# A change to a kernel

A Trainium2 kernel in raw Bass. Each change is traced through the code before it is run; then its result is given, and at the end why.

## The inputs

From the reference program:

~~~python
kernel_name = 'mk_gnn_preln_d4_gnn_r16_955f91'
~~~

The reference program's inputs, by name, type and shape:

~~~text
x: float32 [6250, 128]
src: int32 [200000]
dst: int32 [200000]
edge_attr_64: float32 [200000, 64]
edge_weight: float32 [200000]
edge_weight1: float32 [200000, 1]
node_vec1: float32 [6250, 1]
L0_gnn_W1: float32 [128, 128]
L0_gnn_b1: float32 [128]
L0_gnn_W2: float32 [128, 128]
L0_gnn_b2: float32 [128]
L1_gnn_Wq: float32 [128, 128]
L1_gnn_bq: float32 [128]
L1_gnn_Wk: float32 [128, 128]
L1_gnn_bk: float32 [128]
L1_gnn_Wv: float32 [128, 128]
L1_gnn_bv: float32 [128]
L1_gnn_We: float32 [64, 8]
L1_gnn_be: float32 [8]
L1_gnn_Wc1: float32 [1, 32]
L1_gnn_bc1: float32 [32]
L1_gnn_Wc2: float32 [32, 8]
L1_gnn_bc2: float32 [8]
L1_gnn_Wd1: float32 [1, 16]
L1_gnn_bd1: float32 [16]
L1_gnn_Wd2: float32 [16, 8]
L1_gnn_bd2: float32 [8]
L1_gnn_Wo: float32 [128, 128]
L1_gnn_bo: float32 [128]
L1_gnn_gamma: float32 [128]
L1_gnn_beta: float32 [128]
L2_gnn_w_self: float32 [128, 128]
L2_gnn_b_self: float32 [128]
L2_gnn_w_neigh: float32 [128, 128]
L2_gnn_b_neigh: float32 [128]
L3_gnn_W: float32 [128, 128]
L3_gnn_b: float32 [128]
~~~

## The kernel

This version passes the check below. Parts that the changes do not touch are left out, as marked.

~~~python
from contextlib import ExitStack
import concourse.bass as bass
from concourse import mybir
F32, F32R = mybir.dt.float32, mybir.dt.float32r
F16 = mybir.dt.float16
BF16 = mybir.dt.bfloat16
I16, I32 = mybir.dt.int16, mybir.dt.int32
ALU = mybir.AluOpType
ACT = mybir.ActivationFunctionType
AX = mybir.AxisListType
P = 128
N, E, D = 6250, 200000, 128
# ... lines 13 to 19 left out
WPB = P // WN
# ... lines 21 to 75 left out
HALF = P // 2
# ... lines 77 to 83 left out
    def __call__(self, ins, by=1):
# ... lines 85 to 98 left out
        self.columns, self.groups = -(-self.windows // P), -(-visits // P)
# ... lines 100 to 106 left out
def index_loads(nc, c, src, dst, edge_weight, sb):
# ... lines 108 to 111 left out
    x.pad, x.before = c.x[:, CG:CG + 2, :].bitcast(I32), c.x[0:1, CG + 3, 0:1].bitcast(I32)
    x.s_tables = c.early_sem("ix_tables")
    nf, rest, half = (E // P) // P, E // P % P, E % P
# ... lines 115 to 128 left out
    x.tails_here = c.L.dma(sp.dma_start(x.tail_row[rest:rest + 1, nf, 0:half], dst[whole * P:E].rearrange("(p e) -> p e", e=half)))
# ... lines 130 to 151 left out
    S.dma(pool.dma_start(c.ends_d[whole:whole + 1, 0:2 * P].rearrange("a (k e) -> a k e", k=2)[:, :, half:P], x.pad[0:1, :, half:P]))
    for k, a in enumerate((dst, src)):
        S.dma(pool.dma_start(c.ends_d[whole:whole + 1, k * P:k * P + half], a[whole * P:E].rearrange("(r e) -> r e", e=half)))
# ... lines 155 to 157 left out
    for d, a, k in ((c.dst_d, dst, 0), (c.weight_d, edge_weight, 1)):
        pad = x.pad[:, k, :] if k == 0 else x.pad[:, k, :].bitcast(F32)
        S.dma(pool.dma_start(d[whole + 1:CROWS, :], pad[0:left, :]))
        S.dma(pool.dma_start(d[whole:whole + 1, half:P], pad[0:1, half:P]))
        x.padded = S.dma(pool.dma_start(d[whole:whole + 1, 0:half], a[whole * P:E].rearrange("(r e) -> r e", e=half)))
    return x
def index_tables(nc, c, x, edges):
# ... lines 165 to 172 left out
    with ExitStack() as ctx:
# ... lines 174 to 305 left out
        def read(dest, i0, n, b, t, shift, scale=None):
            wait(ve, t)
            m = min(n * P, dest.shape[1] - i0 * P)
            if scale is None:
                freed[b] = V(ve.tensor_scalar(dest[:, i0 * P:i0 * P + m], ps[:, b, 0:m], shift, None, ALU.add))
            else:
                freed[b] = V(ve.tensor_scalar(dest[:, i0 * P:i0 * P + m], ps[:, b, 0:m], scale, shift, ALU.mult, ALU.add))
        short_tables(((by_rows.firstv_i, c.firstv_d), (by_rows.reg, c.regv_d), (by_rows.place, c.placev_d), (by_nodes.firstv_i, c.first_d), (by_nodes.reg, c.reg_d), (keys.reg, c.kreg_d)))
        edges.batches(0, 4)
        before = []
# ... lines 316 to 426 left out
        self.cti, self.reg, self.headi = sb("k_cti", [P, V2G], I32), sb("k_reg", [P, V2G], I32), sb("k_headi", [P, 1], I32)
        self.row, self.ci, self.cf = sb("k_row", [P, V2G]), sb("k_ci", [P, V2G], I32), sb("k_cf", [P, V2G])
        self.head, self.prev = sb("k_head", [P, 1]), sb("k_prev", [P, V2G])
        self.low, self.high, self.tid = sb("k_low", [P, V2G], I32), sb("k_high", [P, V2G], I32), sb("k_tid", [P, V2G])
        self.rel, self.junk = room[:, 0:V2G, :], sb("k_junk", [P, NB])
        self.ends = c.kw[:].rearrange("p k n -> p (k n)").bitcast(I32)[:, 0:V2G * (2 * P + 1)].rearrange("p (i e) -> p i e", e=2 * P + 1)
        self.sel = c.kw[:].rearrange("p k n -> p (k n)").bitcast(F32)[:, V2G * (2 * P + 1):V2G * (2 * P + 1) + P // UK * P].rearrange("p (l e) -> p l e", e=P)
        self.seg, self.pen = (c.x[:, k * CG:(k + 1) * CG, :] for k in range(2))
        self.flag = c.x[:, 2 * CG:3 * CG, :].bitcast(BF16).rearrange("p i (k e) -> p k i e", k=2)
        halves = room2[:].rearrange("p i e -> p (i e)")[:, 0:V2G * P].rearrange("p (k n) -> p k n", k=2)
        self.relh, self.penh = (halves[:, k, :].bitcast(dt).rearrange("p (i e) -> p i e", e=P) for k, dt in enumerate((F16, BF16)))
    def chain(self, *ins):
        for i in ins:
            m = self.c.V(i)
        wait(self.nc.vector, m)
        return m
    def places(self):
        nc, c, chain = self.nc, self.c, self.chain
        ve, tid_i = nc.vector, self.tid_i
        chain(ve.tensor_scalar(self.low[:], tid_i[:, 0:V2G], EB - 1, None, ALU.bitwise_and), ve.tensor_scalar(self.high[:], tid_i[:, 0:V2G], 4, None, ALU.arith_shift_right))
        chain(ve.scalar_tensor_tensor(out=self.tid[:], in0=self.low[:], scalar=float(VT), in1=self.high[:], op0=ALU.mult, op1=ALU.add),
              ve.tensor_tensor(self.fv[:], self.firsts, c.iota[:, 0:NB], ALU.add))
        for i in range(V2G):
            chain(ve.tensor_scalar(self.junk[:, 0:NB - 1], self.fv[:, 1:NB], self.tid[:, i:i + 1], None, ALU.is_le, ALU.add, accum_out=self.wt[:, i:i + 1]))
        chain(ve.tensor_tensor(self.ct[:], self.tid[:], self.wt[:], ALU.subtract), ve.tensor_scalar(self.w128[:], self.wt[:], float(P), None, ALU.mult))
        chain(ve.tensor_scalar(self.ct[:], self.ct[:], 0.0, NCH - 1.0, ALU.max, ALU.min))
        self.placed = chain(ve.tensor_copy(self.cti[:], self.ct[:]))
        chain(ve.tensor_scalar(self.reg[:], self.wt[:], 3.0 * KW, None, ALU.mult), ve.tensor_scalar(self.ci[:], self.cti[:], EG - 1, None, ALU.bitwise_and), ve.tensor_scalar(self.headi[:], tid_i[:, 0:1], HEADS - 1, None, ALU.bitwise_and),
              ve.tensor_copy(self.sel[:].rearrange("p l (v h) -> p l v h", h=HEADS), c.ident[:, :].rearrange("p (l v) -> p l v", v=UK).unsqueeze(3).to_broadcast([P, P // UK, UK, HEADS])))
        chain(ve.tensor_scalar(self.cf[:], self.ci[:], 1.0 - HEADS, None, ALU.mult), ve.tensor_scalar(self.head[:], self.headi[:], float(EG), None, ALU.mult))
        self.ready = chain(ve.scalar_tensor_tensor(out=self.row[:], in0=self.ct[:], scalar=float(HEADS), in1=self.cf[:], op0=ALU.mult, op1=ALU.add))
    def gather(self):
        pool = self.nc.gpsimd
        wait(pool, self.placed)
        for i in range(V2G):
            self.got = self.c.Q.dma(pool.indirect_dma_start(out=self.ends[:, i, :], out_offset=None, in_=self.c.ends_d[:, :], in_offset=bass.IndirectOffsetOnAxis(ap=self.cti[:, i:i + 1], axis=0)))
    def sources(self):
        ve = self.nc.vector
        wait(ve, self.got)
        return self.chain(ve.tensor_copy(self.rel, self.ends[:, :, P:2 * P]))
    def rows(self, ps):
        nc, c = self.nc, self.c
        ve, pe, V, T = nc.vector, nc.tensor, c.V, c.T
        rows_of = ps[:, 0:P // UK * V2G].rearrange("p (l i) -> p l i", i=V2G)
        wait(pe, (V.sem, V.n))
        for k in range(P // UK):
            t = T(pe.matmul(rows_of[:, k, :], self.sel[:, k, :], self.row[:], start=True, stop=True))
        wait(ve, t)
        whole = NG2 * UK // P * (P // UK)
        V(ve.tensor_scalar(c.index[:, 0:whole, UK].rearrange("p (i l) -> p l i", l=P // UK), rows_of[:, :, 0:V2G - 1], self.head[:, 0:1], None, ALU.add))
        wait(pe, self.chain(ve.tensor_scalar(c.index[:, whole:NG2, UK], rows_of[:, 0:NG2 - whole, V2G - 1], self.head[:, 0:1], None, ALU.add)))
    def masks(self):
        nc, c, chain = self.nc, self.c, self.chain
        ve, pool, S = nc.vector, nc.gpsimd, c.S
        ends, rel, relh, penh, seg, pen, flag, prev = self.ends, self.rel, self.relh, self.penh, self.seg, self.pen, self.flag, self.prev
        chain(ve.tensor_tensor(prev[:], ends[:, :, 2 * P], ends[:, :, 0], ALU.is_equal),
              ve.tensor_tensor(rel, ends[:, :, 0:P], self.w128[:, :].unsqueeze(2).to_broadcast([P, V2G, P]), ALU.subtract))
        chain(ve.tensor_scalar(relh, rel, -1.0, float(P), ALU.max, ALU.min), ve.tensor_scalar(seg, rel, 0.0, P - 1.0, ALU.max, ALU.min))
        chain(ve.tensor_tensor(pen, seg, rel, ALU.is_equal), ve.tensor_tensor(flag[:, 0, :, 1:P], seg[:, :, 1:P], seg[:, :, 0:P - 1], ALU.is_equal),
              ve.scalar_tensor_tensor(out=flag[:, 0, :, 0], in0=ends[:, :, 0], scalar=0.0, in1=prev[:], op0=ALU.is_ge, op1=ALU.mult))
        chain(ve.tensor_tensor(flag[:, 0, :, 1:P], flag[:, 0, :, 1:P], pen[:, :, 1:P], ALU.mult))
        m = chain(ve.tensor_scalar(penh, pen, -1.0, -NEG, ALU.add, ALU.mult), ve.tensor_scalar(flag[:, 1, :, :], flag[:, 0, :, :], -1.0, -NEG, ALU.add, ALU.mult))
        wait(pool, m)
        full = NV2 // P
        for d, t in ((c.rel_d, relh), (c.flag_d[0], flag[:, 0, :, :]), (c.flag_d[1], flag[:, 1, :, :]), (c.pen_d, penh)):
            S.dma(pool.dma_start(d[0:full * P, :].rearrange("(i p) e -> p i e", p=P), t[:, 0:full, :]))
            S.dma(pool.dma_start(d[full * P:NV2, :], t[0:NV2 - full * P, full, :]))
        return (S.sem, S.n)
class EdgeTerms:
    def __init__(self, nc, c, a, ctx):
        self.nc, self.c, self.a = nc, c, a
        def sb(name, shape, dt=F32):
            return ctx.enter_context(nc.sbuf_tensor("et_" + name, shape, dt))
        def psum(name, n=1):
            return ctx.enter_context(nc.psum_tensor("et_" + name, [P, n * 512], F32))
        self.attr, self.attrT = sb("attr", [P, ER, EGROUPS, EG * EF]), sb("attrT", [P, 2, EPAIRS, EG * P])
        self.dist, self.hid = sb("dist", [32 + 8, ER, 2, P]), sb("hid", [P, 2, 2, 2 * P])
        self.out_e, self.out_d = sb("out_e", [P, 2, EG * P]), sb("out_d", [P, 2, 2, P])
        self.we, self.wd, self.pick = sb("we", [P, 2, 32]), sb("wd", [P, 2, HEADS, EG]), sb("pick", [32 + 8, P])
        self.we2, self.wd2, self.wd1 = sb("we2", [P, HEADS]), sb("wd2", [P, HEADS]), sb("wd1", [32 + 8, HD])
# ... lines 507 to 513 stand in the diff
    def weights(self):
        nc, c, a, sp, pool, ve = self.nc, self.c, self.a, self.nc.sync, self.nc.gpsimd, self.nc.vector
        wide = {n: nc.dram_tensor("et_wide_" + n, shape, F32, kind="Internal").ap() for n, shape in (("be", (P // HEADS, HEADS)), ("bd2", (P // (HEADS * EG), HEADS, EG)), ("bd1", (P // HD, HD)))}
        wide2 = nc.dram_tensor("et_wide_wd2", (P // HD, HD * HEADS), F32, kind="Internal").ap()
        for n in ("be", "bd1"):
            sp.dma_start(wide[n], a["L1_gnn_" + n].rearrange("(a n) -> a n", a=1).to_broadcast(list(wide[n].shape))).then_inc(self.s_wide, 16)
        with nc.allow_non_contiguous_dma(reason="a short vector"):
            for k in range(EG):
                sp.dma_start(wide["bd2"][:, :, k:k + 1], a["L1_gnn_bd2"].rearrange("(g n a) -> g n a", g=1, a=1).to_broadcast([P // (HEADS * EG), HEADS, 1])).then_inc(self.s_wide, 16)
        sp.dma_start(wide2, a["L1_gnn_Wd2"].rearrange("k h -> (k h)").rearrange("(a n) -> a n", a=1).to_broadcast([P // HD, HD * HEADS])).then_inc(self.s_wide, 16)
        for k in range(2):
            sp.dma_start(self.we2[k * EF:(k + 1) * EF, :], a["L1_gnn_We"]).then_inc(self.s_w, 16)
            sp.dma_start(self.wd1[32 * k:32 * k + 8, :], a["L1_gnn_Wd1"].to_broadcast([8, HD])).then_inc(self.s_w, 16)
        self.load(0, 0)
        sp.wait_ge(self.s_wide, 16 * 7)
        with nc.allow_non_contiguous_dma(reason="short vectors"):
            sp.dma_start(self.be[:], wide["be"].rearrange("c (n a) -> (c n) a", a=1)).then_inc(self.s_w, 16)
            sp.dma_start(self.bd1[:], wide["bd1"].rearrange("c (n a) -> (c n) a", a=1)).then_inc(self.s_w, 16)
            sp.dma_start(self.bd2[:], wide["bd2"].rearrange("g h (n a) -> (g h n) a", a=1)).then_inc(self.s_w, 16)
            sp.dma_start(self.wd2[:], wide2.rearrange("c (k h) -> (c k) h", h=HEADS)).then_inc(self.s_w, 16)
        for k in range(1, ER):
            self.load(k, k)
        pool.memset(self.we[:], 0.0).then_inc(self.s_z, 1)
        pool.iota(self.bi[:], [[0, 1]], channel_multiplier=1).then_inc(self.s_z, 1)
        ve.wait_ge(self.s_z, 2)
        ve.tensor_scalar(self.bi[:], self.bi[:], 4, None, ALU.arith_shift_right).then_inc(self.s_mk, 1)
        ve.wait_ge(self.s_mk, 1)
        ve.tensor_copy(self.b8[:], self.bi[:]).then_inc(self.s_mk, 1)
        ve.wait_ge(self.s_mk, 2)
        ve.tensor_scalar(self.mk[:], c.iota[:, 0:2 * EG], self.b8[:, 0:1], None, ALU.is_equal).then_inc(self.s_mk, 1)
        pool.wait_ge(self.s_mk, 3)
        pool.wait_ge(self.s_w, 16 * 8)
        made = 0
        for k in range(2):
            rows, low = slice(k * EF, (k + 1) * EF), slice(32 * k, 32 * k + 8)
            for g in range(2):
                pool.tensor_copy(self.we[rows, g, g * HEADS:(g + 1) * HEADS], self.we2[rows, :]).then_inc(self.s_wz, 1)
                made += 1
                pool.wait_ge(self.s_wz, made)
            pool.tensor_tensor(self.wd[:, k, :, :], self.mk[:, k * EG:(k + 1) * EG].unsqueeze(1).to_broadcast([P, HEADS, EG]), self.wd2[:, :].unsqueeze(2).to_broadcast([P, HEADS, EG]), ALU.mult).then_inc(self.s_wz, 1)
            pool.wait_ge(self.s_wz, made + 1)
            pool.tensor_tensor(self.pick[low, :].rearrange("b (c k) -> b c k", k=HD), c.ident[low, low].unsqueeze(2).to_broadcast([8, 8, HD]), self.wd1[low, :].unsqueeze(1).to_broadcast([8, 8, HD]), ALU.mult).then_inc(self.s_wz, 1)
            made += 2
            pool.wait_ge(self.s_wz, made)
    def load(self, i, slot):
        sp, a = self.nc.sync, self.a
        sp.dma_start(self.attr[:, slot, :, :], a["edge_attr_64"][bass.DynSlice(i * EC * P, EC * P), :].rearrange("(g p r) k -> p g (r k)", p=P, r=EG)).then_inc(self.s_attr[slot], 16)
        dist = a["edge_weight1"][bass.DynSlice(i * EC * P, EC * P), :].rearrange("(s g c e) a -> g c s (e a)", s=2, g=2, e=P)
        for g in range(2):
            sp.dma_start(self.dist[32 * g:32 * g + 8, slot, :, :], dist[g]).then_inc(self.s_dist[slot], 16)
    def load_last(self, slot):
        sp, a = self.nc.sync, self.a
        first = (EBATCH - 1) * EC * P
        groups = (E - first) // (EG * P)
        rest = E - first - groups * EG * P
        sp.dma_start(self.attr[:, slot, 0:groups, :], a["edge_attr_64"][first:first + groups * EG * P, :].rearrange("(g p r) k -> p g (r k)", p=P, r=EG)).then_inc(self.s_attr[slot], 16)
        sp.dma_start(self.attr[0:rest // EG, slot, groups, :], a["edge_attr_64"][E - rest:E, :].rearrange("(p r) k -> p (r k)", r=EG)).then_inc(self.s_attr[slot], 16)
        ew = a["edge_weight1"].rearrange("e a -> (e a)")
        for chunk in range(0, EC, 8):
            lo = first + chunk * P
            n = min(8, (E - lo) // P)
            low = chunk // 8 % 2 * 32
            sp.dma_start(self.dist[low:low + n, slot, chunk // 16, :], ew[lo:lo + n * P].rearrange("(c e) -> c e", e=P)).then_inc(self.s_dist[slot], 16)
            if n < 8:
                sp.dma_start(self.dist[low + n:low + n + 1, slot, chunk // 16, 0:E - lo - n * P], ew[lo + n * P:E].rearrange("(c e) -> c e", c=1)).then_inc(self.s_dist[slot], 16)
    def store(self, i, par):
        sp, d = self.nc.sync, self.c.ed_d
        sp.wait_ge(self.s_rd, i + 2)
        sp.wait_ge(self.s_re, i + 2)
        sp.dma_start(d[bass.DynSlice(i * EC * HEADS, EC * HEADS), P:2 * P].rearrange("(s p) n -> p s n", p=P), self.out_d[:, par, :, :]).then_inc(self.s_std[par], 16)
        for m in range(EPAIRS):
            n = 2 * EG * HEADS
            sp.dma_start(d[bass.DynSlice(i * EC * HEADS + m * n, n), 0:P].rearrange("(q r) n -> q r n", r=EG), self.out_e[32 * m:32 * m + 2 * HEADS, par, :].rearrange("q (r n) -> q r n", r=EG)).then_inc(self.s_ste[par], 16)
    def move(self, i, slot, first=False, ahead=True):
        sp = self.nc.sync
        if not first:
            self.store(i - 1, (slot + 1) % 2)
        sp.wait_ge(self.s_pick, i + 1)
        sp.wait_ge(self.s_tr, EPAIRS * i + EPAIRS)
        if ahead:
            self.load(i + ER, slot)
    def moves(self, lo, hi):
        if lo == 0:
            for k in range(ER):
                self.move(k, k, first=k == 0)
            lo = ER
        if hi > lo:
            with self.nc.sync.Fori(lo // ER, hi // ER) as i:
                for k in range(ER):
                    self.move(ER * i + k, k)
    def last_moves(self):
        sp, n = self.nc.sync, EBATCH
        self.store(n - ER - 2, 1)
        sp.wait_ge(self.s_pick, n - ER)
        sp.wait_ge(self.s_tr, EPAIRS * (n - ER))
        self.load_last(0)
        for k in range(1, ER):
            self.move(n - 1 - ER + k, k, ahead=False)
        self.store(n - 2, 1)
        self.store(n - 1, 0)
        for par in range(2):
            turns = len(range(par, n, 2))
            sp.wait_ge(self.s_ste[par], 16 * EPAIRS * turns + 1)
            sp.wait_ge(self.s_std[par], 16 * turns + 1)
    def scalar(self):
        act = self.nc.scalar
        act.wait_ge(self.s_w, 16 * 8)
        for q in self.s_ste + self.s_std:
            act.sem_inc(q, 1)
        def hidden(i, par):
            act.wait_ge(self.s_pick, i + 1)
            act.wait_ge(self.s_dmm, i + 1)
            act.activation(self.hid[:, par, :, :], self.ps_h[:].rearrange("p (g n) -> p g n", g=2)[:, :, 0:2 * P], ACT.Relu, bias=self.bd1[:, 0:1], scale=1.0).then_inc(self.s_hid, 1)
# ... lines 627 to 637 stand in the diff
                act.wait_ge(self.s_emm, i + 1)
            act.copy(self.attrT[:, par, m, :], self.ps_t[m % 2][:]).then_inc(self.s_trr, 1)
        def batch(i, slot, turn, first=False, last=False):
            par = slot % 2
            copy(i, 0, par)
            copy(i, 1, par)
            if not first:
                read_e(i - 1, 1 - par, turn if par else turn - 1)
            copy(i, 2, par)
            copy(i, 3, par)
            read_d(i, par, turn)
            if not last:
                hidden(i + 1, 1 - par)
        hidden(0, 0)
        for k in range(ER):
            batch(k, k, k // 2, first=k == 0)
        with act.Fori(1, EBATCH // ER) as i:
            for k in range(ER):
                batch(ER * i + k, k, 2 * i + k // 2)
        batch(EBATCH - 1, 0, EBATCH // 2, last=True)
        read_e(EBATCH - 1, 0, EBATCH // 2)
    def hidden(self, i, slot, turn, last=False):
        pe = self.nc.tensor
        pe.wait_ge(self.s_dist[slot], 32 * turn + (80 if last else 32))
        pe.wait_ge(self.s_hid, i + 1)
        for g in range(2):
            low = slice(32 * g, 32 * g + 8)
            ins = pe.matmul(self.ps_h[:, g * 512:g * 512 + 2 * P], self.pick[low, :], self.dist[low, slot, :, :].rearrange("c s e -> c (s e)"), start=True, stop=True)
        ins.then_inc(self.s_pick, 1)
    def turn(self, i, slot, m):
        pe = self.nc.tensor
        pe.wait_ge(self.s_trr, EPAIRS * i + m + 1)
        rows = self.attr[:, slot, 2 * m:2 * m + 2, :].rearrange("p g (b n) -> p (g b) n", b=2)
        for r in range(EG):
            ins = pe.transpose(self.ps_t[m % 2][:, r * P:(r + 1) * P], rows[:, r, :], self.c.ident[:])
        ins.then_inc(self.s_tr, 1)
    def product(self, i, par):
# ... lines 675 to 694 stand in the diff
        pe.wait_ge(self.s_attr[slot], 16 * turn + (32 if last else 16))
        self.turn(i, slot, 0)
        self.turn(i, slot, 1)
        if not first:
            self.product(i - 1, 1 - par)
        self.turn(i, slot, 2)
        self.distances(i, par)
        self.turn(i, slot, 3)
        if not last:
            self.hidden(i + 1, (slot + 1) % ER, turn + (slot + 1) // ER, last=ahead_last)
    def batches(self, lo, hi):
        pe = self.nc.tensor
        if lo == 0:
            pe.wait_ge(self.s_wz, 8)
            for q in (self.s_trr, self.s_emm, self.s_dmm):
                pe.sem_inc(q, 2)
            for q in (self.s_re, self.s_rd, self.s_hid):
                pe.sem_inc(q, 1)
            self.hidden(0, 0, 0)
            for k in range(ER):
                self.tensor(k, k, 0, first=k == 0)
            lo = ER
        if hi > lo:
            with pe.Fori(lo // ER, hi // ER) as i:
                for k in range(ER):
                    self.tensor(ER * i + k, k, i)
    def last_batches(self):
        n = EBATCH
        for k in range(ER):
            self.tensor(n - 1 - ER + k, k, n // ER - 1, ahead_last=k == ER - 1)
        self.tensor(n - 1, 0, n // ER, last=True)
        self.product(n - 1, 0)
def pairs(keys):
    return keys.rearrange("p (v u) -> p v u", u=2)
def window_bank(ps, k):
    return ps[:, k * 512:k * 512 + WCOL]
def pairs_of_one_hots(ve, out, iota, keys, width, n=UV // 2):
    return ve.tensor_tensor(out, iota[:, 0:width, :].unsqueeze(1).to_broadcast([P, n, width, 2]), pairs(keys).unsqueeze(2).to_broadcast([P, n, width, 2]), ALU.is_equal)
class CountBuild:
    def __init__(self, nc, c, ctx):
        self.nc, self.c = nc, c
        self.row_hot = ctx.enter_context(nc.sbuf_tensor("ba_row", [P, 2, UV, VR, 2], BF16))
        self.hi_hot = ctx.enter_context(nc.sbuf_tensor("ba_hi", [P, 2, UV, NB, 2], BF16))
        self.packed = ctx.enter_context(nc.sbuf_tensor("ba_packed", [P, 2, UV, CW, 2], BF16))
        self.mov = ctx.enter_context(nc.sbuf_tensor("ba_mov", [P, HOTS // 2, NB, CW, 2], BF16))
        self.sta = ctx.enter_context(nc.sbuf_tensor("ba_sta", [P, HOTS // 2, P, 2], BF16))
        self.stage = ctx.enter_context(nc.sbuf_tensor("ba_stage", [P, 2, NB * HALF], F32))
        self.ps = ctx.enter_context(nc.psum_tensor("ba_ps", [P, BANKS * 512], F32))
        self.s_row, self.s_parts, self.s_hot, self.s_vis, self.s_evict, self.s_clear = (c.sem("ba_" + n) for n in ("row", "parts", "hot", "vis", "evict", "clear"))
        self.s_store = [c.sem(f"ba_store{k}") for k in range(2)]
    def start(self):
        ve, pe, act = self.nc.vector, self.nc.tensor, self.nc.scalar
        ve.sem_inc(self.s_hot, UNIT + 1)
        wait(pe, self.c.regs_stored)
        wait(act, self.c.regs_stored)
        pe.sem_inc(self.s_vis, HOTS)
        act.sem_inc(self.s_evict, 1)
        act.sem_inc(self.s_clear, SLOTS - 1)
        for k in range(SLOTS // QUADW):
            self.clear(k)
        for q in self.s_store:
            act.sem_inc(q, 1)
    def quad(self, k):
        return self.ps[:, k * QUADW * SLOT:(k + 1) * QUADW * SLOT].rearrange("p (t n) -> p t n", t=QUADW)[:, :, 0:CCOL]
    def clear(self, k):
        self.nc.scalar.activation(self.quad(k), self.c.iota2[:].rearrange("p n u -> p (n u)").rearrange("p (t n) -> p t n", t=QUADW), ACT.Copy, scale=0.0).then_inc(self.s_clear, QUADW)
    def hots(self, t, par):
        ve, c = self.nc.vector, self.c
        u, visits = slice(par * UV, (par + 1) * UV), bass.DynSlice(t, UNIT)
        row, hi, packed = self.row_hot[:, par, :, :, :], self.hi_hot[:, par, :, :, :], self.packed[:, par, :, :, :]
        ve.wait_ge(self.s_hot, t + 1)
        pairs_of_one_hots(ve, row, c.iota2, c.row[:, visits], VR, UV).then_inc(self.s_row, UNIT)
        pairs_of_one_hots(ve, hi, c.iota2, c.hi[:, visits], NB, UV).then_inc(self.s_parts, UNIT)
        ve.wait_ge(self.s_row, t + UNIT)
        ve.scalar_tensor_tensor(out=packed, in0=row[:, :, 0:CW, :], scalar=LOW, in1=row[:, :, CW:VR, :], op0=ALU.mult, op1=ALU.add).then_inc(self.s_parts, UNIT)
        ve.wait_ge(self.s_vis, t + UNIT)
        pairs_of_one_hots(ve, self.sta[:, u, :, :], c.iota2, c.lo[:, visits], P, UV)
        ve.wait_ge(self.s_parts, t * 2 + 2 * UNIT)
        ve.tensor_tensor(self.mov[:, u, :, :, :], hi.unsqueeze(3).to_broadcast([P, UV, NB, CW, 2]), packed.unsqueeze(2).to_broadcast([P, UV, NB, CW, 2]), ALU.mult).then_inc(self.s_hot, UNIT)
    def registers(self, unit):
# ... lines 775 to 777 left out
    def visits(self, t, unit, par, needed):
# ... lines 779 to 781 left out
        for k in range(UNIT):
# ... lines 783 to 785 left out
            pe.matmul(self.ps[:, bass.DynSlice(regs[k], CCOL)], self.sta[:, u, :, k % 2], self.mov[:, u, :, :, k % 2].rearrange("p h d -> p (h d)"), start=False, stop=True, skip_group_check=True).then_inc(self.s_vis, 1)
# ... lines 787 to 808 left out
        for par in range(2):
            act.wait_ge(self.s_store[par], 16 * (NBV // 2) + 1)
class WeightBuild:
# ... lines 812 to 822 left out
        self.more = c.x[:].rearrange("p b d -> p (b d)").rearrange("p (h n) -> p h n", h=2)
# ... lines 824 to 837 left out
    def clear(self, k):
        self.nc.scalar.activation(window_bank(self.ps, k), self.c.iota2[:].rearrange("p n u -> p (n u)")[:, 0:WCOL], ACT.Copy, scale=0.0).then_inc(self.s_clear, 1)
# ... lines 840 to 852 left out
    def visit(self, t, u, regs):
# ... lines 854 to 859 left out
        for k in range(3):
            ins = pe.matmul(self.ps[:, bass.DynSlice(place, WCOL)], self.sta[:, k, u // 2, :, u % 2], self.mov[:, u // 2, :, u % 2], start=False, stop=True, skip_group_check=True)
        if u % 2 == 1:
            ins.then_inc(self.s_vis, 2)
    def window_ends(self, b, half):
        return self.nc.values_load_multi_w_load_instructions(self.c.vend[0:1, bass.DynSlice(b * WPB + half * (WPB // 2), WPB // 2)], engines=(mybir.EngineType.Activation,), min_val=0, max_val=NVIS, skip_runtime_bounds_check_because="visit numbers by construction")[1]
    def evict(self):
        c, act = self.c, self.nc.scalar
        half = WPB // 2
        stages = [self.stage[:], self.more[:, 0, :], self.more[:, 1, :]]
        def block(b, place, turn):
            for k in range(WPB):
                par = (2 * place + k // half) % 3
                stage = stages[par]
                if k % half == 0:
                    ends = self.window_ends(b, k // half)
                    act.wait_ge(self.s_store[par], 16 * (4 * turn + (2 * place + k // half) // 3) + 1)
                act.wait_ge(self.s_vis, (ends[k % half] & TABLE) + self.ring)
                act.copy(stage[:, (k % half) * WCOL:(k % half + 1) * WCOL], window_bank(self.ps, k % WBANKS)).then_inc(self.s_evict, 1)
                act.wait_ge(self.s_evict, b * WPB + k + 2)
                self.clear(k % WBANKS)
                if k % half == half - 1:
                    act.dma_start(c.adw_d[bass.DynSlice(b, 1), :].rearrange("a (k p n) -> (a p) k n", k=WPB, n=WCOL)[:, k // half * half:(k // half + 1) * half, :], stage.rearrange("p (k n) -> p k n", n=WCOL)).then_inc(self.s_store[par], 16)
# ... lines 883 to 888 left out
        for par in range(3):
# ... lines 890 to 955 left out
    def inc(self, ins, by=1):
# ... lines 957 to 959 left out
class Norm:
# ... lines 961 to 972 left out
    def factors(self):
# ... lines 974 to 986 left out
        a = A(act.activation(rstd[:], mv[:, :, 1], ACT.Sqrt, bias=self.eps[:, 0:1], scale=1.0 / D))
# ... lines 988 to 992 left out
    def rows(self, dest, src, b, relu=True):
        self.nc.scalar.activation(dest[:, bass.DynSlice(b, 1), :].rearrange("p a d -> p (a d)"), src[:, bass.DynSlice(b, 1), :].rearrange("p a d -> p (a d)"), ACT.Relu if relu else ACT.Identity, bias=self.nbias[:, bass.DynSlice(b, 1)], scale=self.rstd[:, bass.DynSlice(b, 1)]).then_inc(self.s_rows, 1)
# ... lines 995 to 1004 left out
    def roots(self, b):
        return self.nc.scalar.activation(self.rstd[:, b], self.mv[:, b, 1], ACT.Sqrt, bias=self.eps[:, 0:1], scale=1.0 / D)
# ... lines 1007 to 1024 left out
class Gate:
    def __init__(self, nc, c, sb):
        CH = 32
        self.nc, self.c = nc, c
        self.hid, self.prod, self.sums = sb("ga_hid", [P, NB, CH]), sb("ga_prod", [P, NB, CH]), sb("ga_sums", [P, NB, HEADS])
# ... lines 1030 to 1035 left out
    def run(self):
        pool, hid, prod = self.nc.gpsimd, self.hid[:], self.prod[:]
# ... lines 1038 to 1040 left out
        self.chain(pool.tensor_tensor(hid, v.unsqueeze(2).to_broadcast(hid.shape), self.per_node(w1), ALU.mult))
        self.chain(pool.tensor_tensor(hid, hid, self.per_node(b1), ALU.add))
        self.chain(pool.tensor_scalar(hid, hid, 0.0, None, ALU.max))
        for h in range(HEADS):
            self.chain(pool.tensor_tensor(prod, hid, self.per_node(w2[:, :, h]), ALU.mult))
            n = hid.shape[2]
# ... lines 1047 to 1060 left out
    def inc(self, ins, by=1):
# ... lines 1062 to 1094 left out
class Split:
# ... lines 1096 to 1099 left out
    def rows(self, t):
        act, norm, q = self.nc.scalar, self.c.norm, self.q
        q.low.wait(act, t - 1)
        for k in range(7):
            b = 7 * t + k
            act.activation(self.h[:, t % 2, k, :], self.c.x[:, b, :], ACT.Relu, bias=norm.nbias[:, b:b + 1], scale=norm.rstd[:, b:b + 1]).then_inc(norm.s_rows, 1)
# ... lines 1106 to 1120 left out
        self.at = sb("cl_at", [P, 2])
class CountLayer:
# ... lines 1123 to 1125 left out
        self.at = rooms.at
# ... lines 1127 to 1154 left out
        at = self.at[:, k % 2:k % 2 + 1]
# ... lines 1156 to 1173 left out
    def merge(self, i, k):
# ... lines 1175 to 1178 left out
        if here(i, NB):
            q.aggT.wait(pe, i - 1)
            if self.e.self_term:
                q.own.wait(pe, i + 1)
                pe.matmul(opened[:, 0:P], self.own[:, k % 2, :], self.c.ident[:], start=True, stop=False, skip_group_check=True)
            ins = pe.matmul(opened[:, 0:P], agg, rows[:, P:2 * P], start=not self.e.self_term, stop=False, skip_group_check=True)
        if here(i - 1, NB):
            ins = pe.matmul(closed[:, 0:P], agg, rows[:, 0:P], start=False, stop=True, skip_group_check=True)
# ... lines 1187 to 1242 left out
def add_to_rows(c, bias):
    pool = c.nc.gpsimd
    return c.G(pool.tensor_tensor(c.x[:], c.x[:], bias.unsqueeze(1).to_broadcast([P, NB, D]), ALU.add))
def first_layer(nc, c, w, ctx):
# ... lines 1247 to 1272 left out
    def bias():
        wait(nc.gpsimd, rows_done)
        marks.append(add_to_rows(c, w.b2[:, :]))
    layer.pool(bias)
# ... lines 1277 to 1285 left out
def last_layer(nc, c, h, weights, tiles, aggT, banks, out):
# ... lines 1287 to 1293 left out
    def load(g, par, turn, last=False):
# ... lines 1295 to 1297 left out
    def agg(g, par, turn, last=False, first=False):
# ... lines 1299 to 1309 left out
    def scalar(g, par, turn, last=False):
# ... lines 1311 to 1314 left out
    def products(g, par, last=False):
# ... lines 1316 to 1320 left out
    def vector(g, par, turn, last=False):
# ... lines 1322 to 1331 left out
    for bias in weights.biases:
        wait(ve, c.V(ve.tensor_tensor(c.x[:], c.x[:], bias[:, :].unsqueeze(1).to_broadcast([P, NB, D]), ALU.add)))
# ... lines 1334 to 1364 left out
class GinEpilogue:
# ... lines 1366 to 1380 left out
    def read_middle(t, r, k):
# ... lines 1382 to 1384 left out
        q.midT.inc(act.activation(t.midT[:, k % 2, :], t.ps_mid[:, 0:P], ACT.Relu, bias=t.w.b1[:, 0:1], scale=1.0))
# ... lines 1386 to 1431 left out
def attention_layer(nc, c, a, following, out):
# ... lines 1433 to 1439 left out
    def alloc(ctx):
        def sb(name, shape, dt=F32):
            return ctx.enter_context(nc.sbuf_tensor("at_" + name, shape, dt))
        def psum(name, shape):
            return ctx.enter_context(nc.psum_tensor("at_" + name, shape, F32))
        return sb, psum
# ... lines 1446 to 1455 left out
    more = following()
# ... lines 1457 to 1489 left out
def project(nc, c, a, alloc, row, gathers, kp, v_d, h_d, x_d):
    ve, pe, act, pool, sp = nc.vector, nc.tensor, nc.scalar, nc.gpsimd, nc.sync
    V, T, A, G, L = c.V, c.T, c.A, c.G, c.L
    with ExitStack() as ctx:
        sb, psum = alloc(ctx)
# ... lines 1495 to 1497 left out
        sums = sb("gate", [P, NB, HEADS])
# ... lines 1499 to 1516 left out
        ps_t, ps_q = ([psum(f"ps{n}{k}", [P, 512]) for k in range(RT)] for n in "tq")
        ps_p = [psum(f"psp{k}", [P, 512]) for k in range(RP)]
# ... lines 1519 to 1531 left out
        def queries(q):
# ... lines 1533 to 1537 left out
            for b in members(q):
                ins = pe.matmul(ps_q[q % RT][:, (b % QUAD) * D:(b % QUAD + 1) * D], hT[:, b, :], wqvk[:, 0, :], start=True, stop=True, skip_group_check=True)
# ... lines 1540 to 1606 left out
        def add_biases(k):
            ve.wait_ge(s_t, SEVEN * (k + 1))
            for x, bias in ((h, bo), (c.x, beta)):
                x = x[:, k * SEVEN:(k + 1) * SEVEN, :]
                g = V(ve.tensor_tensor(x, x, bias[:, :].unsqueeze(1).to_broadcast([P, SEVEN, D]), ALU.add))
# ... lines 1612 to 1665 left out
def edge_scores(nc, c, alloc, gathers, kp, d_d, m_d):
    ve, pe, act, pool, sp = nc.vector, nc.tensor, nc.scalar, nc.gpsimd, nc.sync
    V, L = c.V, c.L
    with ExitStack() as ctx:
        sb, psum = alloc(ctx)
# ... lines 1671 to 1679 left out
        ps_k, ps_o = psum("psk", [P, KB * 512]), psum("pso", [P, 512])
        s_hot, s_k, s_kr, s_o, s_half, s_sc = (c.sem("sc_" + k) for k in ("hot", "k", "kr", "o", "half", "sc"))
# ... lines 1682 to 1745 left out
        def expand(par, r, u, place):
            at = place_of(r, u)
            for part in range(3):
                ins = pe.matmul(ps_k[:, at:at + KW], hot[:, par, sum(ROUNDS[:r]) + u, :], kp[:].rearrange("p j k n -> p (j k n)")[:, bass.DynSlice(place + part * KW, KW)], start=part == 0, stop=part == 2, skip_group_check=True)
            return ins
        def places_of(g, half):
            return nc.values_load_multi_w_load_instructions(kz[0:1, bass.DynSlice(g * UK + half * HK, HK)], engines=(mybir.EngineType.PE,), min_val=0, max_val=(NB - 1) * 3 * KW, skip_runtime_bounds_check_because="the table holds places by construction")[1]
# ... lines 1753 to 1774 left out
        def tensor_group(g, par, turn, building, first=False):
# ... lines 1776 to 1837 left out
        def vector_group(g, par, turn, ring, lap, building, first=False, last=False, ahead=True, next_built=True):
# ... lines 1839 to 1892 left out
        self.taken, self.through, self.ends_here = t("taken", [P, 1]), t("through", [P, 1]), t("ends_here", [P, 1])
# ... lines 1894 to 2014 left out
def segment_sums(nc, c, alloc, d_d, m_d, wsum_d, carries, ring, room, weights, rows):
    ve, pe, act, sp = nc.vector, nc.tensor, nc.scalar, nc.sync
    V, T, A = c.V, c.T, c.A
    with ExitStack() as ctx:
        sb, psum = alloc(ctx)
        TB, RB, PR = QUAD, 4, 4
        back = room.rearrange("p (r t e) -> p r t e", r=RB, t=TB)
        ps_c = psum("psc", [P, 512])
        ps_b = [psum(f"psb{k}", [P, 512]) for k in range(RB)]
# ... lines 2024 to 2099 left out
        for par in range(RB):
# ... lines 2101 to 2117 left out
    return sb("at", [P, NB], I32), sb("some", [P, NB]), sb("none", [P, NB]), sb("last", [P, NB]), sb("place_tmp", [P, 3, NB], I32), sb("end_places", [P, 2, NB])
def places_of_ends(nc, c, sb):
    ve, V = nc.vector, c.V
    at, some, none, last, tmp, c.end_places = c.ends_tiles
# ... lines 2122 to 2147 left out
        self.nc, self.c, self.a, self.alloc, self.row, self.d, self.ends, self.carries = nc, c, a, alloc, row, d, ends, carries
        self.parts, self.cast, self.room, self.sage, self.linear, self.tiles = parts, cast, room, sage, linear, tiles
# ... lines 2150 to 2154 left out
        sp, a, row, here = self.nc.sync, self.a, self.row, self.w_here
# ... lines 2156 to 2166 left out
def attention_output(nc, c, o, ctx):
    ve, pe, act, pool, sp = nc.vector, nc.tensor, nc.scalar, nc.gpsimd, nc.sync
    V, T = c.V, c.T
    at, some, none, placed = o.ends
    d, carries, sage, tiles, v, h, wo, gamma = o.d, o.carries, o.sage, o.tiles, o.v, o.h, o.wo, o.gamma
# ... lines 2172 to 2174 left out
    sb, psum = o.alloc(ctx)
# ... lines 2176 to 2178 left out
    ps_t = [psum(f"p3t{k}", [P, 1024]) for k in range(2)]
    ps_p = [psum(f"p3p{k}", [P, 1024]) for k in range(2)]
# ... lines 2181 to 2187 left out
    half = NB * HALF
    raw = [tiles[1][:, k * half:(k + 1) * half].rearrange("p (h n) -> p h n", n=HALF) for k in (0, 2, 1)]
# ... lines 2190 to 2243 left out
    def scalar():
        for t in range(turns + 2):
# ... lines 2246 to 2257 left out
            if 0 <= t - 1 < turns:
                q["factor"].wait(act, t)
                for b in range((t - 1) * SEVEN, t * SEVEN):
                    ins = act.activation(v[:, b, :], h[:, b, :], ACT.Identity, bias=ny.nbias[:, b:b + 1], scale=ny.rstd[:, b:b + 1])
# ... lines 2262 to 2266 left out
    def vector():
# ... lines 2268 to 2271 left out
        def scale(t):
# ... lines 2273 to 2307 left out
        for t in range(turns + 3):
            if t < turns:
                scale(t)
# ... lines 2311 to 2328 left out
    def biases():
        bias = sage.biases[0][:]
        w_here.wait(pool, loaded)
        wait(pool, c.G(pool.tensor_tensor(bias, bias, sage.biases[1][:], ALU.add)), rows_done)
        marks.append(add_to_rows(c, bias))
# ... lines 2334 to 2360 left out
        c.after = ctx
# ... lines 2362 to 2489 left out
~~~

## The check

Each version is built for the chip and then run in the instruction-level simulator with its race detector on. The run must end, and the outputs must be finite and agree with the reference within bounds. A version can fail by a data race, a semaphore race, a deadlock, NaN or inf, wrong values, a read of memory that it has not written, or a refusal by the build. The simulator fills memory that was never written with NaN and refuses most reads of bytes that still belong to an earlier tile.

## Change 1, to the kernel above

~~~diff
--- before.py
+++ after.py
@@ -507,7 +507,7 @@
         self.b8, self.bi, self.mk = sb("b8", [P, 1]), sb("bi", [P, 1], I32), sb("mk", [P, 2 * EG])
         self.be, self.bd2, self.bd1 = (sb(n, [P, 1]) for n in ("be", "bd2", "bd1"))
         self.ps_t = [psum(f"t{k}") for k in range(2)]
-        self.ps_e, self.ps_h = psum("e", 2), psum("h", 2)
+        self.ps_e, self.ps_d, self.ps_h = psum("e"), psum("d"), psum("h", 2)
         self.s_wide, self.s_w, self.s_mk, self.s_z, self.s_wz, self.s_tr, self.s_trr, self.s_emm, self.s_dmm, self.s_hid, self.s_pick, self.s_re, self.s_rd, self.s_go = (c.early_sem("et_" + n) for n in ("wide", "w", "mk", "z", "wz", "tr", "trr", "emm", "dmm", "hid", "pick", "re", "rd", "go"))
         self.s_ste, self.s_std = ([c.early_sem(f"et_st{n}{k}") for k in range(2)] for n in "ed")
         self.s_attr, self.s_dist = ([c.early_sem(f"et_{n}{k}") for k in range(ER)] for n in ("attr", "dist"))
@@ -627,11 +627,11 @@
         def read_e(i, par, turn):
             act.wait_ge(self.s_emm, i + 3)
             act.wait_ge(self.s_ste[par], 16 * EPAIRS * turn + 1)
-            act.activation(self.out_e[:, par, :].rearrange("q (p b r) -> q r b p", b=2, r=2), self.ps_e[:].rearrange("q (r n) -> q r n", r=2)[:, :, 0:2 * P].rearrange("q r (b p) -> q r b p", b=2), ACT.Identity, bias=self.be[:, 0:1], scale=1.0).then_inc(self.s_re, 1)
+            act.activation(self.out_e[:, par, :], self.ps_e[:], ACT.Identity, bias=self.be[:, 0:1], scale=1.0).then_inc(self.s_re, 1)
         def read_d(i, par, turn):
             act.wait_ge(self.s_dmm, i + 3)
             act.wait_ge(self.s_std[par], 16 * turn + 1)
-            act.activation(self.out_d[:, par, :, :], self.ps_e[:, 2 * P:4 * P].rearrange("p (s e) -> p s e", s=2), ACT.Identity, bias=self.bd2[:, 0:1], scale=1.0).then_inc(self.s_rd, 1)
+            act.activation(self.out_d[:, par, :, :], self.ps_d[:, 0:2 * P].rearrange("p (s e) -> p s e", s=2), ACT.Identity, bias=self.bd2[:, 0:1], scale=1.0).then_inc(self.s_rd, 1)
         def copy(i, m, par):
             act.wait_ge(self.s_tr, EPAIRS * i + m + 1)
             if m == 0:
@@ -675,20 +675,19 @@
         pe = self.nc.tensor
         pe.wait_ge(self.s_trr, EPAIRS * i + EPAIRS + 2)
         pe.wait_ge(self.s_re, i + 1)
-        pe.wait_ge(self.s_rd, i + 2)
         pe.sem_inc(self.s_go, 1)
         for g in range(2):
             for r in range(2):
                 half = slice(r * EF, (r + 1) * EF)
                 for m in range(EPAIRS):
-                    ins = pe.matmul(self.ps_e[32 * m:32 * m + 32, r * 512:r * 512 + 2 * P], self.we[half, g, :], self.attrT[half, par, m, g * 2 * P:(g + 1) * 2 * P], start=g == 0, stop=g == 1, skip_group_check=True)
+                    ins = pe.matmul(self.ps_e[32 * m:32 * m + 32, :].rearrange("q (p b r) -> q r b p", b=2, r=2)[:, r, :, :], self.we[half, g, :], self.attrT[half, par, m, g * 2 * P:(g + 1) * 2 * P].rearrange("k (b p) -> k b p", b=2), start=g == 0, stop=g == 1, skip_group_check=True)
         ins.then_inc(self.s_emm, 1)
     def distances(self, i, par):
         pe = self.nc.tensor
         pe.wait_ge(self.s_hid, i + 2)
-        pe.wait_ge(self.s_re, i + 1)
+        pe.wait_ge(self.s_rd, i + 1)
         for g in range(2):
-            ins = pe.matmul(self.ps_e[64 * g:64 * g + 64, 2 * P:4 * P], self.wd[:].rearrange("p c h r -> p (c h r)"), self.hid[:, par, g, :], start=True, stop=True)
+            ins = pe.matmul(self.ps_d[64 * g:64 * g + 64, 0:2 * P], self.wd[:].rearrange("p c h r -> p (c h r)"), self.hid[:, par, g, :], start=True, stop=True)
         ins.then_inc(self.s_dmm, 1)
     def tensor(self, i, slot, turn, first=False, last=False, ahead_last=False):
         pe, par = self.nc.tensor, slot % 2
~~~

### Trace

1. The diff, hunk by hunk.
 - Allocation: `ps_e` goes from two banks to one, a new one-bank `ps_d` appears, and `ps_h` keeps two.
 - `read_e`: a whole-bank read of `ps_e` goes straight into `out_e`. `read_d`: the source becomes `ps_d[:, 0:2 * P]`.
 - `product`: the wait on `s_rd` is removed. The output of both `r` becomes an interleaved view of the single `ps_e` bank, and the moving operand is viewed as `k b p`.
 - `distances`: the wait changes from `s_re` to `s_rd` at `i + 1`, and the output moves to `ps_d`.

2. Sizes. The `b=2` split in `turn` feeds 128-column transposes from `EG * EF`, and `edge_attr_64` gives EF = 64, so EG = 4. `wd` flattens to 64 columns (2 * HEADS * EG), so HEADS = 8. The stationary `we` is 32 wide and `ps_e` rows run `32 * m` to `32 * m + 32`, so EPAIRS = 4 covers 128 partitions.
 PSUM here was 2 (t) + 2 (e) + 2 (h) = 6 banks. It is now 2 + 1 + 1 + 2 = 6, so space does not change.

3. Does the new column order agree with the old one? Before, `read_e` placed bank r, column b * 128 + p, at output column `p * 4 + b * 2 + r`.
 Now the matmul output is viewed as `"q (p b r) -> q r b p"` with r fixed. Element (b, p) goes to column p * 4 + b * 2 + r, and the copy out is straight: 512 columns of `ps_e` into EG * P = 512 of `out_e`. The mapping is the same. The moving view has b outer and p inner, 2 × 128 = 256 elements, matching the output's 2 × 128.

4. Is the strided output legal? Each matmul writes 256 fp32 elements with p stepping 4 elements, all inside one 2 KiB bank. The Trainium skill's PSUM page says a non-contiguous PSUM pattern slows matmuls; it does not forbid one. Partitions come from dim 0 only. Legal.

5. Does removing `pe.wait_ge(self.s_rd, i + 2)` from `product` expose anything? It guarded `read_d(i)`, which read `ps_e[:, 2 * P:4 * P]`, the upper half of the bank that `product` wrote for r = 0. That data now lives in `ps_d`, a separate bank.
 `ps_e` itself is guarded by `pe.wait_ge(self.s_re, i + 1)`. `s_re` is pre-incremented by 1, so `product(0)` passes at 1 and `product(5)` needs 6, which is 1 plus `read_e(0..4)`. Closed by that line.

6. Does `distances` overwrite `ps_d` too early? It needs `s_rd >= i + 1`. With the pre-increment of 1, `distances(0)` passes at 1 and `distances(7)` needs 8, meaning `read_d(0..6)` have finished. In the other direction, `read_d(i)` waits for `s_dmm >= i + 3`: two pre-increments plus `distances(0..i)`. Both directions hold through the last batch.

7. Can the waits form a cycle? The PE order in batch i is turn 0, turn 1, `product(i-1)`, turn 2, `distances(i)`, turn 3, `hidden(i+1)`. The ACT order is copy 0, copy 1, `read_e(i-1)`, copy 2, copy 3, `read_d(i)`, `hidden(i+1)`.
 `product(i-1)` needs `s_re >= i`, set by `read_e(i-2)` in ACT's previous batch. `distances(i)` needs `s_rd >= i + 1`, set by `read_d(i-1)`, also in the previous batch. Every wait looks backwards. The final `product(EBATCH-1)` likewise needs the preceding `read_e`. No cycle.

8. Are all read bytes written? `read_d` reads 128 partitions × 256 columns of `ps_d`; g = 0, 1 each write 64 partitions × 256 columns. `read_e` reads 128 × 512; m covers the partitions, and r = 0, 1 cover the even and odd columns. Nothing read stays unwritten.

9. How do the accumulation groups behave now that both r share a bank? The loop is g outer, then r, then m, with `start=g == 0, stop=g == 1`. For quadrant m the order is:
 - g=0, r=0, start: clears the written bits of the bank × quadrant m, writes even columns and sets their bits.
 - g=0, r=1, start: clears the bits of the same bank × quadrant again, the even columns' included, then writes odd columns and sets only those bits.
 - g=1, r=0, no start: the even columns' bits are clear.
 - g=1, r=1, no start: the odd columns' bits are set, so it adds.
 By the Trainium skill's PSUM page, `first_mm` clears the whole 2 KiB bank on the quadrants written, and a matmul without it overwrites where the bit is clear. The third matmul therefore overwrites the even columns. Before, r chose the bank (`r * 512`), so the two open groups never met.

10. Does that overwrite change values? `we` is zeroed by `pool.memset(self.we[:], 0.0)` and then filled only at `self.we[rows, g, g * HEADS:(g + 1) * HEADS]`. So `we[:, 1, 0:8]` is zero.
 The g=1 product is zero on rows 0..7 of each quadrant. Adding it would keep the g=0 terms; overwriting replaces them with 0. Rows 8..15 come out right, because their g=0 term was zero.
 So on every even column, the first eight rows of each quadrant lose We · attr, and `read_e` adds only the bias. `store` sends `32 * m:32 * m + 2 * HEADS`, which includes those rows, to `ed_d`. A quarter of the stored edge terms are bias alone. `skip_group_check=True` asks to skip the group check, so a refusal by that check is unlikely.

11. Is there also a conflict between row tiles? r = 0 uses stationary partitions 0–63 and r = 1 uses 64–127, now writing one bank. The skill's PSUM page says that different row tiles may not write one bank at the same time. The same quadrant recurs after four matmuls, and nothing but queue order stands between. This is a possible collision on hardware, dependent on overlap; the printed lines do not decide whether the race detector models it.

12. Weighing. Waits, mapping, space and coverage hold. The bit clearing in step 9 follows from program order alone on every schedule and leaves finite but wrong edge terms in every batch, feeding the attention scores. The row-tile overlap is only possible. The forecast is that the run ends with finite outputs outside the bounds.

Verdict before the run: it gives wrong values (chance of passing: 7 in 100).

### Result

The version failed with a data race.

~~~text
PsumBankConflict: PSUM bank conflict (core 0): PE WRITE(et_e) and the earlier PE WRITE(et_e) both use PSUM bank 2, partitions 0-31, and nothing orders them: the earlier instruction is PE instruction #115 and engine PE is only synchronized with PE instructions through #104. PSUM collision: two Tensor Engine matmuls from different row tiles (stationary operands at SBUF partitions 0 and 64, tiling mode 64x32) write the same PSUM bank quadrant (partitions 0-31 and 0-31) without ordering. The PE array runs different row tiles of one tiling mode concurrently; on trn2 this is NRT error 1004 (PSUM_COLLISION) at 4 or more fp32 columns per matmul and silently wrong sums at 1-2 columns.
Prior Instruction I-863 :  PE Matmult out=[dt.float32@et_e_set:[[512, 32], [2, 2], [4, 128]]] in=[dt.float32@et_attrT_set:[[4096, 64], [1, 256]], dt.float32@et_we_set:[[64, 64], [1, 32]]] start_tensor_calc=True stop_tensor_calc=False tile_size=(64, 32) tile_position=(0, 0) 
Current Instruction I-867 :  PE Matmult out=[dt.float32@et_e_set+1:[[512, 32], [2, 2], [4, 128]]] in=[dt.float32@et_attrT_set+262144:[[4096, 64], [1, 256]], dt.float32@et_we_set+4096:[[64, 64], [1, 32]]] start_tensor_calc=True stop_tensor_calc=False tile_size=(64, 32) tile_position=(64, 0) 
~~~

## Trying a fix

Step 11 found this: I-863 and I-867 write et_e, bank 2, partitions 0-31, from row tiles 0 and 64. Stationaries spanning all 128 rows, with zeros in the other half, put both r in one row tile. Step 9's second start, not reached by the message, must go too.

~~~diff
--- before.py
+++ after.py
@@ -503,5 +503,5 @@
         self.dist, self.hid = sb("dist", [32 + 8, ER, 2, P]), sb("hid", [P, 2, 2, 2 * P])
         self.out_e, self.out_d = sb("out_e", [P, 2, EG * P]), sb("out_d", [P, 2, 2, P])
-        self.we, self.wd, self.pick = sb("we", [P, 2, 32]), sb("wd", [P, 2, HEADS, EG]), sb("pick", [32 + 8, P])
+        self.we, self.wd, self.pick = sb("we", [P, 2, 2, 32]), sb("wd", [P, 2, HEADS, EG]), sb("pick", [32 + 8, P])
         self.we2, self.wd2, self.wd1 = sb("we2", [P, HEADS]), sb("wd2", [P, HEADS]), sb("wd1", [32 + 8, HD])
         self.b8, self.bi, self.mk = sb("b8", [P, 1]), sb("bi", [P, 1], I32), sb("mk", [P, 2 * EG])
@@ -548,5 +548,5 @@
             rows, low = slice(k * EF, (k + 1) * EF), slice(32 * k, 32 * k + 8)
             for g in range(2):
-                pool.tensor_copy(self.we[rows, g, g * HEADS:(g + 1) * HEADS], self.we2[rows, :]).then_inc(self.s_wz, 1)
+                pool.tensor_copy(self.we[rows, k, g, g * HEADS:(g + 1) * HEADS], self.we2[rows, :]).then_inc(self.s_wz, 1)
                 made += 1
                 pool.wait_ge(self.s_wz, made)
@@ -679,7 +679,6 @@
         for g in range(2):
             for r in range(2):
-                half = slice(r * EF, (r + 1) * EF)
                 for m in range(EPAIRS):
-                    ins = pe.matmul(self.ps_e[32 * m:32 * m + 32, :].rearrange("q (p b r) -> q r b p", b=2, r=2)[:, r, :, :], self.we[half, g, :], self.attrT[half, par, m, g * 2 * P:(g + 1) * 2 * P].rearrange("k (b p) -> k b p", b=2), start=g == 0, stop=g == 1, skip_group_check=True)
+                    ins = pe.matmul(self.ps_e[32 * m:32 * m + 32, :].rearrange("q (p b r) -> q r b p", b=2, r=2)[:, r, :, :], self.we[:, r, g, :], self.attrT[:, par, m, g * 2 * P:(g + 1) * 2 * P].rearrange("k (b p) -> k b p", b=2), start=g == 0 and r == 0, stop=g == 1, skip_group_check=True)
         ins.then_inc(self.s_emm, 1)
     def distances(self, i, par):
~~~

Every product matmul now starts at SBUF partition 0 with 128 rows, so one row tile writes each quadrant. The zero half adds nothing. One start per quadrant clears the bank; r=1 then overwrites clear odd columns, and g=1 adds to both. The s_wz count stays 8. The risk is 256 more SBUF bytes per partition, whose total is not printed; it seems small. Chance of passing: 86 in 100.

The patched version passed the check.

The run confirms that the patched `product` passes, but not on a chip, where it was not run. The patch cures both faults and keeps the change, giving up the overlap of two row tiles. "Step 9's second start, not reached by the message, must go too" is false twice: I-867 (`start_tensor_calc=True`) is that start, and making `r` the outer loop could have kept it. The start edit was not tested alone.

## Why change 1 failed

The deciding rule stands in the PSUM page of the Trainium skill and in the message: different row tiles of one tiling mode may not write one bank × quadrant at the same time, and queue order does not keep them apart. The original kernel was protected by `r * 512`, one bank per row tile.

A chip could be harmed too, where the two matmuls overlap: the page records error 1004 at four or more fp32 columns per matmul, and here there are 256. This version on a chip: not run.

The trace in hindsight. Step 11 found the right pair, then set it aside: "the printed lines do not decide whether the race detector models it". The check runs with its race detector on and counts a data race as a failure. Step 11 itself noted that nothing but queue order stands between the matmuls, and for two row tiles of one tiling mode in one bank × quadrant that is what the check rejects whatever the actual overlap. Step 12, "only possible", therefore ranked it too low: the pair is unordered in program text on every schedule, and it comes before any g = 1 matmul. The forecast in step 12 that the run ends with finite outputs was wrong: the check stopped at I-867.

Steps 9 and 10 hold by the PSUM page, but the harm they describe appears only at the g = 1 matmuls, which the failing run did not reach, so no run showed it. The patched version does not have it: with `start=g == 0 and r == 0` no second start clears the even columns' bits, the g = 0 matmul of r = 1 overwrites odd columns whose bits are clear, and both g = 1 matmuls add.

To carry over. When a change merges PSUM outputs that sat in separate banks, compare the start partitions of the stationary operands: matmuls from different row tiles of one tiling mode into one bank × quadrant need more than queue order. Check too whether a second `start=True` clears an open group's bits there.
